# A change to a kernel

A Trainium2 kernel in raw Bass. Each change is traced through the code before it is run; then its result is given, and at the end why.

## The inputs

From the reference program:

~~~python
kernel_name = 'mk_sandwich_d1_jaxref_r4_69f4ca'
~~~

The reference program's inputs, by name, type and shape:

~~~text
L0_attn_x: float32 [32, 512, 256]
L0_attn_Wq: float32 [256, 256]
L0_attn_bq: float32 [256]
L0_attn_Wk: float32 [256, 64]
L0_attn_bk: float32 [64]
L0_attn_Wv: float32 [256, 64]
L0_attn_bv: float32 [64]
L0_attn_Wo: float32 [256, 256]
L0_attn_bo: float32 [256]
L0_ffn_gate_w: float32 [256, 16]
L0_ffn_gate_b: float32 [16]
L0_ffn_shared_wg: float32 [256, 128]
L0_ffn_shared_wu: float32 [256, 128]
L0_ffn_shared_wd: float32 [128, 256]
L0_ffn_experts_wg: float32 [16, 256, 128]
L0_ffn_experts_wu: float32 [16, 256, 128]
L0_ffn_experts_wd: float32 [16, 128, 256]
~~~

## The kernel

This version passes the check below. Parts that the changes do not touch are left out, as marked.

~~~python
from contextlib import ExitStack
import numpy as np
import concourse.bass as bass
from concourse import mybir
F32 = mybir.dt.float32
BF16 = mybir.dt.bfloat16
I32 = mybir.dt.int32
U32 = mybir.dt.uint32
ALU = mybir.AluOpType
ACT = mybir.ActivationFunctionType
AX_X = mybir.AxisListType.X
P = 128
B, T, D = 32, 512, 256
NT = T // P
NC = D // P
H, G, DH = 16, 4, 16
HG = H // G
E, I = 16, 128
# ... lines 19 to 27 left out
SPLIT_AT = EARLY_FINALS = 20
TILES = [(n * T * 2 + E * (P - 1)) // P for n in (SPLIT_AT, B - SPLIT_AT)]
ALL_TILES = sum(TILES)
STRIDE = max(SPLIT_AT, B - SPLIT_AT) * T + P
LIST = E * STRIDE + P
# ... lines 33 to 40 stand in the diff
RSQRT_SEED = float(0x5F3759DF)
MAX_UNITS = [(0, 0, 4, 128, 128), (1, 0, 4, 256, 256), (2, 0, 2, 384, 512), (2, 2, 2, 384, 512),
             (3, 0, 2, 512, 512), (3, 2, 2, 512, 512)]
EXP_UNITS = [(0, h, 1) for h in range(HG)] + [(1, h, 1) for h in range(HG)] + [(2, 0, 2), (2, 2, 2), (3, 0, 4)]
# ... lines 45 to 71 left out
SIDE = {
# ... lines 73 to 105 left out
    "plan_limits": (1, 6),
# ... lines 107 to 120 left out
    order = []
# ... lines 122 to 150 left out
def count_of(steps):
    numbers = {}
    for c in TURNS:
        for _, step, arg, ahead in TURN:
# ... lines 155 to 160 left out
def first_of_tail(steps, numbers):
    return min(numbers[step, arg, c + ahead] for c in (B, B + 1) for _, step, arg, ahead in TURN
               if step in steps and has(step, c + ahead))
D_TAIL = first_of_tail(FOR_DVE, D_NO)
# ... lines 165 to 171 stand in the diff
TAIL_TILES = {(B, 0): [7, 8, 9, 10], (B, 1): list(range(11)), (B, 2): list(range(11)), (B, 3): list(range(11)),
              (B + 1, 0): list(range(11)), (B + 1, 1): list(range(5))}
def tail_tiles():
    slots = [(c, (g, e)) for (c, g), es in TAIL_TILES.items() for e in es]
    return {slot: t for t, slot in enumerate(slots)}
TILE_IN = tail_tiles()
class Pause:
    def __init__(self, eng, cell, zeros=None, done=None):
        self.eng, self.cell, self.zeros, self.done = eng, cell[:, 0:1], zeros, done
    def __call__(self, number=None, later=False):
        if self.done is None:
            self.eng.memset(self.cell, 0.0)
            return
        if later:
            self.eng.wait_ge(self.done, number)
        self.eng.tensor_tensor(self.cell, self.zeros, self.zeros, ALU.add).then_inc(self.done, 1)
class Steps:
    def __init__(self, eng, sem, per):
        self.eng, self.sem, self.per = eng, sem, per
    def begin(self, n):
        self.base, self.c = self.per * n, 0
    def did(self, ins):
        ins.then_inc(self.sem, 1)
        self.c += 1
    def settle(self):
        self.eng.wait_ge(self.sem, self.base + self.c)
# ... lines 198 to 208 left out
def rsqrt_refine(dve, steps, out, work):
    for _ in range(3):
# ... lines 211 to 214 left out
        steps.did(dve.scalar_tensor_tensor(out=out, in0=work[0], scalar=1.5, in1=out, op0=ALU.add, op1=ALU.mult))
# ... lines 216 to 219 left out
def layer(nc, a, out):
    ctx = ExitStack()
    with ctx:
        def sb(name, shape, dt=F32):
            return ctx.enter_context(nc.sbuf_tensor(name, shape, dt))
        def sem(name):
            return ctx.enter_context(nc.semaphore(name))
# ... lines 227 to 231 left out
        sorted_dram = [dram(f"sorted_dram{k}", [LIST, ROW]) for k in range(2)]
        y_dram = dram("y_dram", [2 * TOKENS + ALL_TILES * P, D])
# ... lines 234 to 237 left out
        rope = sb("rope", [P, 4, T])
# ... lines 239 to 242 left out
        wgu = sb("wgu", [P, E + 1, NC, 2 * I])
# ... lines 244 to 248 left out
        before = sb("before", [P, P], BF16)
        ones_bf = sb("ones_bf", [P, P], BF16)
        iota_e = sb("iota_e", [P, E])
# ... lines 252 to 259 stand in the diff
        weights_in = sem("weights_in")
        consts = sem("consts")
        experts_in = sem("experts_in")
# ... lines 263 to 269 stand in the diff
def programs(nc, a, out, v):
    (q_stack_dram, k_stack_dram, h2_dram, sorted_dram) = (
        v[n] for n in ("q_stack_dram", "k_stack_dram", "h2_dram", "sorted_dram"))
    (wq, wkv, bq, bk, rope, wo, bo, gate_w, act_bias, wgu, wd) = (
        v[n] for n in ("wq", "wkv", "bq", "bk", "rope", "wo", "bo", "gate_w", "act_bias", "wgu", "wd"))
    (ident, ident_bf, mask_max, mask_exp, before, ones_bf, iota_e, token) = (
# ... lines 276 to 283 stand in the diff
    with ctx:
        def sb(name, shape, dt=F32):
            return ctx.enter_context(nc.sbuf_tensor(name, shape, dt))
        def psum(name, shape):
            return ctx.enter_context(nc.psum_tensor(name, shape, F32))
        def sem(name):
            return v["keep"].enter_context(nc.semaphore(name))
# ... lines 291 to 316 left out
        h2 = sb("h2", [P, 2, NT, ROW])
# ... lines 318 to 326 left out
        top_at = sb("top_at", [P, NT, 8], U32)
        expert = sb("expert", [P, NT, 2])
# ... lines 329 to 333 left out
        slot = [sb(f"slot{k}", [P, NT, 2], U32) for k in range(2)]
        routed_pos = sb("routed_pos", [P, NT, 2])
        tile_ends, tiles_of, jumps, spare = (sb(n, [P, E]) for n in ("tile_ends", "tiles_of", "jumps", "spare"))
        tiles_i = sb("tiles_i", [P, E], I32)
        past, jumped = sb("past", [P, TQ, E]), sb("jumped", [P, TQ, E])
# ... lines 339 to 371 left out
        plan_steps, planned = sem("plan_steps"), sem("planned")
# ... lines 373 to 376 left out
    block = v["keep"].enter_context(nc.Block())
    @block.sync
    def _(sp):
        tile_turn, rest_of_experts = sync_experts(sp)
        loads = [(wq[:, :, :, :].rearrange("p c o n -> p c (o n)"), a["wq"].rearrange("(c p) n -> p c n", p=P)),
                 (wkv[:, :, :], a["wkv"].rearrange("(c p) n -> p c n", p=P)),
                 (bq[:, :], a["bq"]), (bk[:, :], a["bk"]), (rope[:, :, :], a["rope"])]
# ... lines 384 to 388 left out
        for dst, src in loads:
            sp.dma_start(dst, src).then_inc(weights_in, 16)
        assert len(loads) == N_LOADS
        def load_expert(e):
            if e >= 1:
                sp.wait_ge(doubled, e + 1)
            gate, up, down = (a["eg"][e], a["eu"][e], a["ed"][e]) if e < E else (a["sg"], a["su"], a["sd"])
            sp.dma_start(wgu[:, e, :, 0:I], gate.rearrange("(c p) n -> p c n", p=P)).then_inc(experts_in, 16)
            sp.dma_start(wgu[:, e, :, I:], up.rearrange("(c p) n -> p c n", p=P)).then_inc(experts_in, 16)
            sp.dma_start(wd[:, e, :], down).then_inc(experts_in, 16)
        def store_parts(b, unit):
# ... lines 400 to 404 left out
            for part in range(PARTS):
                if unit < 2:
                    half = slice(unit * DH // 2, (unit + 1) * DH // 2)
                    dst = q_stack_dram[b % 2, Q_BLOCKS[part], half].rearrange("k d h t -> (d h) k t")
# ... lines 409 to 414 left out
                sp.dma_start(dst, src.unsqueeze(1).to_broadcast([src.shape[0], copies, T])) \
# ... lines 416 to 442 left out
        for c in TURNS:
            for at, step, arg, ahead in TURN:
# ... lines 445 to 460 left out
                if at == SIDE["store_q1"] and exists(c + 2):
                    store_parts(c + 2, 1)
                if at == SIDE["store_k"] and exists(c + 2):
# ... lines 464 to 474 stand in the diff
    def _(pool):
        prepare_experts, tile_turn, rest_of_experts = gpsimd_experts(pool)
        pause = Pause(pool, pool_cell, zero_col[0:1, 0:1], paused)
        pool.memset(ident[:, :], 0.0).then_inc(consts, 1)
        pool.memset(ident_bf[:, :], 0.0).then_inc(consts, 1)
        pool.memset(mask_max[:, :], 0.0).then_inc(consts, 1)
        pool.memset(mask_exp[:, :], 0.0).then_inc(consts, 1)
        pool.memset(before[:, :], 0.0).then_inc(consts, 1)
        pool.memset(ones_bf[:, :], 1.0).then_inc(consts, 1)
        pool.memset(zero_col[:, :], 0.0).then_inc(consts, 1)
        pool.memset(counts[:, NT, :], 0.0).then_inc(consts, 1)
        pool.memset(zero_heads[:, :, :], 0.0).then_inc(consts, 1)
        pool.memset(eps[:, :], EPS).then_inc(consts, 1)
        pool.memset(minus_half[:, :], -0.5).then_inc(consts, 1)
        pool.wait_ge(consts, 11)
        for m in (ident, ident_bf):
            pool.affine_select(out=m[:, :], in_=m[:, :], compare_op=ALU.not_equal, fill=1.0, base=0,
                               pattern=[[-1, P]], channel_multiplier=1).then_inc(consts, 1)
        pool.affine_select(out=mask_max[:, :], in_=mask_max[:, :], compare_op=ALU.is_ge, fill=MASKED,
                           base=0, pattern=[[-1, P]], channel_multiplier=1).then_inc(consts, 1)
        pool.affine_select(out=mask_exp[:, :], in_=mask_exp[:, :], compare_op=ALU.is_ge, fill=MASKED,
                           base=0, pattern=[[1, P]], channel_multiplier=-1).then_inc(consts, 1)
        pool.affine_select(out=before[:, :], in_=before[:, :], compare_op=ALU.is_ge, fill=1.0,
                           base=0, pattern=[[-1, P]], channel_multiplier=1).then_inc(consts, 1)
# ... lines 499 to 506 stand in the diff
        pool.iota(token[:, :], pattern=[[P, NT]], base=0, channel_multiplier=1,
                  allow_small_or_imprecise_dtypes=True).then_inc(consts, 1)
        def split(b, unit, stage):
# ... lines 510 to 521 left out
            if stage:
                k = stage - 1
                steps.did(pool.tensor_tensor(parts[k], r, zero_col[0:n, :].to_broadcast([n, T]), ALU.add))
                steps.settle()
                steps.did(pool.tensor_tensor(parts[2] if k == 1 else r, r, parts[k], ALU.subtract))
            elif unit == 0:
                steps.did(pool.tensor_tensor(r, roped_q[:, 0, 0, :], roped_q[:, 1, 1, :], ALU.subtract))
# ... lines 529 to 532 left out
        def split_max(b, pair):
# ... lines 534 to 545 left out
            steps.did(pool.tensor_tensor(negmax_rest[:, :, :], src, parts[0], ALU.subtract))
# ... lines 547 to 549 left out
            steps.did(pool.tensor_tensor(parts[2], negmax_rest[:, :, :], parts[1], ALU.subtract))
            steps.end()
        def root(kind, b, used):
# ... lines 553 to 572 left out
                root_steps_of.settle()
                pool.tensor_tensor(h2_std[:, b, :], var[:, :], out, ALU.mult)
                pool.tensor_tensor(h2_mean[:, b, :], moments[:, kind, :, 0], zero_heads[:, 0, 0:NT], ALU.add)
            root_steps_of.did(pool.tensor_tensor(guess[:, :], moments[:, kind, :, 0], out, ALU.mult))
# ... lines 577 to 590 stand in the diff
                pause(b, b >= 1)
            for k in range(2):
                pool.indirect_dma_start(
                    out=sorted_dram[b // SPLIT_AT][:, :], in_=h2[:, k, j, :], in_offset=None,
                    out_offset=bass.IndirectOffsetOnAxis(ap=slot[b % 2][:, j, k:k + 1], axis=0),
                ).then_inc(scattered[b % 2], 16)
        def divide(b, g):
# ... lines 598 to 601 left out
            pool.tensor_tensor(heads[:, :, g % 2 * DH:(g % 2 + 1) * DH], by_token[:, :, 0:DH],
                               inverse[:, :].unsqueeze(2).to_broadcast([P, T // 32, DH]), ALU.mult) \
                .then_inc(heads_ready, 1)
        root_steps_of = Steps(pool, root_steps, 0)
        root_steps_of.base = root_steps_of.c = 0
        for c in TURNS:
            for at, step, arg, ahead in TURN:
# ... lines 609 to 613 left out
                if step != "side":
                    continue
                if exists(c - 2):
# ... lines 617 to 624 stand in the diff
                    if at == SIDE["root_proj"]:
                        root(LN_PROJ, c - 1, proj_normed)
                    if at == SIDE["root_2"]:
# ... lines 628 to 630 left out
                if exists(c + 2) and c + 2 > 0:
# ... lines 632 to 636 left out
                            split(c + 2, 1, stage)
                    for stage in range(3):
                        if at == SIDE["split2" + "abc"[stage]]:
# ... lines 640 to 646 stand in the diff
    def _(pe):
        tile_turn, rest_of_experts = tensor_experts(pe)
        pe.wait_ge(consts, N_CONSTS)
# ... lines 650 to 691 left out
        def for_dve(step, arg, b):
# ... lines 693 to 696 left out
            if step in ("qe", "kk"):
                if step == "qe" and arg == 0:
                    if b == 0:
                        pe.wait_ge(weights_in, 16 * N_LOADS)
# ... lines 701 to 717 left out
            elif step == "pl":
                part = PLAN_AT.index(b)
                pe.wait_ge(planned, part + 1)
                for w in ((0, 1), (2,))[arg]:
                    for q in range(TQ):
                        at = (w % 2 * TQ + q) * P
                        ins = pe.transpose(ps[:, at:at + P], tile_plan[:, part, w, q:q + 1].to_broadcast([P, P]),
                                           ident[:, :])
            ins.then_inc(d_full, 1)
        def for_act(step, arg, b):
# ... lines 728 to 739 left out
            elif step == "rg":
                pe.wait_ge(doubled, 1)
# ... lines 742 to 760 left out
        for c in TURNS:
            for at, step, arg, ahead in TURN:
                b = c + ahead
                if step == "side" and (c, at) in TILE_IN:
                    tile_turn(TILE_IN[c, at])
# ... lines 766 to 771 left out
                elif step == "P":
                    weigh(b, *arg)
                elif step in FOR_DVE:
# ... lines 775 to 781 stand in the diff
    def _(act):
        tile_turn, rest_of_experts = scalar_experts(act)
        def double_weights(e):
            act.wait_ge(experts_in, 16 * 3 * (e + 1))
            act.activation(wgu[:, e], wgu[:, e], ACT.Copy, scale=2.0).then_inc(doubled, 1)
# ... lines 787 to 824 left out
        def take_v_t(b):
            number = D_NO["kk", 0, b]
            if b == 0:
                act.wait_ge(weights_in, 16 * N_LOADS)
# ... lines 829 to 831 left out
        def normalise(kind, dst, src, b, part, done):
# ... lines 833 to 837 left out
            if part:
                ins.then_inc(done, 1)
        for c in TURNS:
            for at, step, arg, ahead in TURN:
                b = c + ahead
                if step == "side":
                    if c == -3 and at == (3, 10):
                        act.wait_ge(weights_in, 16 * N_LOADS)
                        act.activation(gate_w[:, :, :], gate_w[:, :, :], ACT.Copy, scale=2.0).then_inc(doubled, 1)
# ... lines 847 to 859 left out
                    if (c, at) in TILE_IN:
                        tile_turn(TILE_IN[c, at])
                elif not exists(b):
                    continue
                elif step == "E":
                    exp(b, *arg)
                elif step in FOR_ACT:
# ... lines 867 to 873 stand in the diff
    def _(dve):
        take_plan, split_rows, tile_turn, rest_of_experts = vector_experts(dve)
        pause = Pause(dve, dve_cell)
        dve.memset(ks[KR:P, :, :, :], 1.0).then_inc(stack_ones, 1)
        dve.wait_ge(consts, N_CONSTS)
# ... lines 879 to 899 left out
        def reduce_max(b, g, u):
# ... lines 901 to 907 left out
            dve.tensor_reduce(negmax[:, g // 2, j, at:at + nh], src, AX_X, ALU.max, negate=True) \
                .then_inc(d_taken, 1)
        def take(step, arg, b):
# ... lines 911 to 913 left out
            if step == "qe":
                if arg == 0 and b == 0:
                    dve.wait_ge(weights_in, 16 * N_LOADS)
                if arg == 0 and b >= 1:
                    dve.wait_ge(split_steps, SPLITS * (3 * b - 2) + 1)
                dve.scalar_tensor_tensor(out=roped_q[:, arg, :, :], in0=ps.unsqueeze(1).to_broadcast([P, 2, T]),
                                         scalar=bq[:, arg:arg + 1], in1=rope[:, 0:2, :],
                                         op0=ALU.add, op1=ALU.mult).then_inc(d_taken, 1)
            elif step == "kk":
# ... lines 923 to 925 left out
                for dst, src, k in ((roped_k[:, 0, :], both, 2), (roped_k[even, 1, :], odd, 3)):
                    dve.scalar_tensor_tensor(out=dst, in0=ps[src, :], scalar=bk[src, :], in1=rope[src, k, :],
                                             op0=ALU.add, op1=ALU.mult)
                dve.wait_ge(v_t_ready, b + 1)
                dve.scalar_tensor_tensor(out=roped_k[odd, 1, :], in0=ps[even, :], scalar=bk[even, :],
                                         in1=rope[even, 3, :], op0=ALU.add, op1=ALU.mult).then_inc(d_taken, 1)
            elif step == "op":
                dve.tensor_tensor(proj[:, 2 * arg:2 * arg + 2, :], ps.rearrange("p (j n) -> p j n", j=2),
                                  bo[:, :].unsqueeze(1).to_broadcast([P, 2, D]), ALU.add) \
# ... lines 935 to 963 left out
        def name_choice(b):
# ... lines 965 to 970 left out
            route.did(dve.tensor_copy(expert[:, :, :], top_at[:, :, 0:2]))
            route.did(dve.reciprocal(top_sum[:, :], top_sum[:, :]))
        def weigh_choice(b):
            route.settle()
            for k in range(2):
                route.did(dve.tensor_tensor(h2[:, k, :, D + 1], top[:, :, k], top_sum[:, :], ALU.mult))
                route.did(dve.tensor_scalar(h2[:, k, :, D].bitcast(I32), token[:, :], 2.0, float(k),
                                           ALU.mult, ALU.add))
            for k in range(2):
                route.did(dve.tensor_tensor(onehot[:, :, k, :], iota_e[:, :].unsqueeze(1).to_broadcast([P, NT, E]),
                                           expert[:, :, k].unsqueeze(2).to_broadcast([P, NT, E]),
# ... lines 982 to 985 left out
        def first_split(unit):
# ... lines 987 to 989 left out
            first = Steps(dve, split_steps, 3 * SPLITS)
            first.begin(0)
            first.c = SPLITS * unit
            first.settle()
            if unit == 0:
                dve.wait_ge(d_taken, D_NO["qe", 1, 0] + 1)
                first.did(dve.tensor_tensor(r, roped_q[:, 0, 0, :], roped_q[:, 1, 1, :], ALU.subtract))
            elif unit == 1:
                first.did(dve.tensor_tensor(r, roped_q[:, 0, 1, :], roped_q[:, 1, 0, :], ALU.add))
            else:
                dve.wait_ge(d_taken, D_NO["kk", 0, 0] + 1)
                first.did(dve.tensor_tensor(r, roped_k[:, 0, :], roped_k[:, 1, :], ALU.add))
            for k in range(2):
                first.settle()
                first.did(dve.tensor_copy(parts[k], r))
                first.settle()
                first.did(dve.tensor_tensor(parts[2] if k == 1 else r, r, parts[k], ALU.subtract))
        def count(ps, number, b):
            if b not in (0, SPLIT_AT):
                route.did(dve.tensor_copy(counts[:, 0, :], counts[:, NT, :]))
            else:
                route.did(dve.memset(counts[:, 0, :], 0.0))
            for j in range(NT):
                route.settle()
                route.did(dve.tensor_tensor(counts[:, j + 1, :], counts[:, j, :],
                                           ps[:, (NT + j) * E:(NT + j + 1) * E], ALU.add))
            route.settle()
            dve.tensor_tensor(place[:, :, :], ps[:, 0:NT * E].rearrange("p (j e) -> p j e", j=NT),
                              counts[:, 0:NT, :], ALU.add).then_inc(d_taken, 1)
# ... lines 1019 to 1024 left out
            route.did(dve.tensor_reduce(routed_pos[:, :, :], placed[:, :, :, :], AX_X, ALU.add))
# ... lines 1026 to 1028 left out
            route.did(dve.tensor_scalar(token[:, :], token[:, :], float(T), None, ALU.add))
            route.settle()
            dve.scalar_tensor_tensor(out=slot[b % 2][:, :, :], in0=expert[:, :, :], scalar=float(STRIDE),
# ... lines 1032 to 1034 left out
        plan = Steps(dve, plan_steps, PLAN_STEPS)
        def do(ins):
            plan.did(ins)
            plan.settle()
        def plan_ends(half):
            plan.begin(half)
            do(dve.tensor_scalar(tiles_i[:, :], counts[:, NT, :], float(P - 1), None, ALU.add))
            do(dve.tensor_scalar(tiles_i[:, :], tiles_i[:, :], 7, None, ALU.arith_shift_right))
            do(dve.tensor_copy(tiles_of[:, :], tiles_i[:, :]))
            src, dst = tiles_of, jumps
            for k in (1, 2, 4, 8):
# ... lines 1046 to 1078 stand in the diff
                b = c + ahead
                if step == "side":
                    if c - 2 in (SPLIT_AT - 1, B - 1):
                        if at == SIDE["plan_ends"]:
                            plan_ends((c - 2) // SPLIT_AT)
                        if at == SIDE["plan_tiles"]:
                            plan_tiles((c - 2) // SPLIT_AT)
                        if at == SIDE["plan_limits"]:
                            plan_limits((c - 2) // SPLIT_AT)
# ... lines 1088 to 1120 left out
                    if (c, at) in TILE_IN:
                        tile_turn(TILE_IN[c, at])
# ... lines 1123 to 1130 left out
                elif step in FOR_DVE:
                    take(step, arg, b)
                    if b == 0 and step == "qe" and arg == 1:
                        first_split(0)
# ... lines 1135 to 1147 stand in the diff
    with ctx:
        def sb(name, shape, dt=F32):
            return ctx.enter_context(nc.sbuf_tensor(name, shape, dt))
        def psum(name, shape):
            return ctx.enter_context(nc.psum_tensor(name, shape, F32))
        def sem(name):
            return v["keep"].enter_context(nc.semaphore(name))
        wgu, wd, ident, zero_col, row_no = (v[n] for n in ("wgu", "wd", "ident", "zero_col", "row_no"))
        h2_std, h2_mean, tile_plan = v["h2_std"], v["h2_mean"], v["tile_plan"]
        sorted_dram, y_dram, h2_dram = (v[n] for n in ("sorted_dram", "y_dram", "h2_dram"))
        plan_row = sb("plan_row", [1, 2, 2, TQ * P], I32)
        limits = sb("limits", [P, TQ * P])
        below = sb("below", [P, TQ * P])
        keep = sb("keep", [P, 2, TQ * P], I32)
        aside = sb("aside", [P, 2, TQ * P], I32)
        own_row = sb("own_row", [P, 2, TQ * P])
        rows = sb("rows", [P, RD, ROW])
        rows_t = sb("rows_t", [P, 2, NC, P])
        gate = sb("gate", [P, 2, P])
# ... lines 1167 to 1187 left out
        numbered, kept = sem("numbered"), sem("kept")
# ... lines 1189 to 1209 left out
    def part_of_tile(t):
        return (0, t) if t < TILES[0] else (1, t - TILES[0])
# ... lines 1212 to 1226 left out
    def sync_experts(sp):
        def load_rows(t):
# ... lines 1229 to 1231 left out
                sp.wait_ge(d_taken, D_NO["pl", 0, PLAN_AT[0]] + 1)
            if t == TILES[0]:
                sp.wait_ge(d_taken, D_NO["pl", 0, PLAN_AT[1]] + 1)
# ... lines 1235 to 1242 stand in the diff
                sp.wait_ge(named, t - RD + 1)
            sp.dma_start(rows[:, k, :], sorted_dram[part][bass.ds(at, P), :]).then_inc(rows_loaded[k], 16)
        def load_h2(b):
            if b == 0:
# ... lines 1247 to 1249 left out
                sp.wait_ge(v["gates_exped"], B)
                sp.wait_ge(v["ln_ready"][2], B)
                sp.wait_ge(v["headst_ready"], 2 * B)
                sp.wait_ge(weighed, len(P_NO))
                sp.wait_ge(d_taken, len(D_NO))
                sp.wait_ge(a_taken, len(A_NO))
                sp.wait_ge(kept, 6)
                for i in range(2):
                    sp.wait_ge(v["scattered"][i], 16 * 2 * NT * B // 2)
            if b >= NH:
                sp.wait_ge(x1_back, b - NH + 1)
            sp.dma_start(h2_in[:, b % NH], h2_dram[b].rearrange("(j p) d -> p j d", p=P)) \
                .then_inc(h2_loaded[b % NH], 16)
        def load_y(b):
            if b == 0 or b == SPLIT_AT:
                for k in range(YD):
                    sp.wait_ge(y_stored[k], 16 * stores_of(TILES[0] if b == 0 else ALL_TILES, k))
# ... lines 1267 to 1274 left out
        def turn(t):
            if t == 0:
                for n in range(AHEAD):
                    load_rows(n)
            if t + AHEAD < ALL_TILES:
                load_rows(t + AHEAD)
            if H2_FROM <= t < H2_FROM + 3 * NH and (t - H2_FROM) % 3 == 0:
                load_h2((t - H2_FROM) // 3)
            if Y_FROM <= t < Y_FROM + NY:
                load_y(t - Y_FROM)
            for b, i in final_steps(t):
                if i == 0:
                    if b >= 3:
                        store(b - 3)
                        load_h2(b - 2 + NH - 1)
                if i == 1 and b + NY < EARLY_FINALS:
                    load_y(b + NY)
# ... lines 1292 to 1302 left out
        return turn, rest
    def gpsimd_experts(pool):
        pause = Pause(pool, v["pool_cell"][:, 1:2], zero_col[0:1, 0:1], paused)
        def prepare():
            front_is_free(pool)
            pool.iota(own_row[:, :, :], pattern=[[TILES[0] * P, 2], [P, TQ * P]], base=2 * TOKENS, channel_multiplier=1,
                      allow_small_or_imprecise_dtypes=True).then_inc(numbered, 1)
        def store_y(t):
            k = t % YD
            pool.wait_ge(named, t + 1)
            pool.wait_ge(y_taken, t + 1)
            pause(t, t >= 1)
            pool.indirect_dma_start(
# ... lines 1316 to 1328 stand in the diff
                pool.wait_ge(finished, b - NS + 1)
            pool.tensor_tensor(summed[:, b % NS], y_in[:, b % NY, :, 0, :], y_in[:, b % NY, :, 1, :], ALU.add) \
                .then_inc(pair_added, 1)
        def root(b):
# ... lines 1333 to 1358 left out
            steps.end()
            pool.tensor_tensor(shift[:, b % 2, :], h2_mean[:, b, :], var[:, :], ALU.subtract) \
                .then_inc(norm_ready, 1)
# ... lines 1362 to 1376 stand in the diff
                    root(b - 2)
                if b < B:
                    add_pair(b)
        return prepare, turn, rest
    def tensor_experts(pe):
        expert = {}
# ... lines 1383 to 1387 left out
                ins = pe.transpose(ps_t[:, c * P:(c + 1) * P], rows[:, t % RD, c * P:(c + 1) * P], ident[:, :])
            ins.then_inc(turned, 1)
        def name_expert(t):
# ... lines 1391 to 1397 stand in the diff
                pe.wait_ge(hid_ready, t - 1)
            for c in range(NC):
                ins = pe.matmul(ps_gu[t % 2][:, 0:2 * I], rows_t[:, t % 2, c, :], wgu[:, expert[t], c, :],
# ... lines 1401 to 1407 left out
        def down(t):
# ... lines 1409 to 1411 left out
            pe.matmul(ps_y[t % 2][:, 0:D], hid_t[:, t % 2, :], wd[:, expert[t], :], start=True, stop=True) \
                .then_inc(y_done, 1)
        def s_turn(b):
# ... lines 1415 to 1420 left out
            elif b == EARLY_FINALS:
                pe.wait_ge(turned_out, ALL_TILES)
                pe.wait_ge(hid_t_ready, ALL_TILES)
# ... lines 1424 to 1430 left out
        def s_gates(b):
            pe.wait_ge(s_turned_out, NC * (b + 1))
            if b == EARLY_FINALS:
                pe.wait_ge(hid_ready, ALL_TILES)
            elif b > EARLY_FINALS:
                pe.wait_ge(s_gated, b)
            for c in range(NC):
                ins = pe.matmul(bank_g(b)[:, :], wgu[:, E, c, 0:I], h2t[:, b % 2, c, :],
                                start=(c == 0), stop=(c == NC - 1))
            ins.then_inc(s_gate_done, 1)
        def s_ups(b):
            if b >= 1:
                pe.wait_ge(s_hid_ready, b)
            for c in range(NC):
                ins = pe.matmul(bank_u(b)[:, :], wgu[:, E, c, I:2 * I], h2t[:, b % 2, c, :],
                                start=(c == 0), stop=(c == NC - 1))
            ins.then_inc(s_up_done, 1)
        def s_down(b):
# ... lines 1449 to 1451 left out
            elif b == EARLY_FINALS + 1:
                pe.wait_ge(y_taken, ALL_TILES)
# ... lines 1454 to 1459 left out
        def turn(t):
            if t == 0:
                pe.wait_ge(v["doubled"], E + 2)
                pe.wait_ge(v["experts_in"], 16 * 3 * (E + 1))
                pe.wait_ge(d_taken, D_TAIL)
                pe.wait_ge(a_taken, A_TAIL)
# ... lines 1466 to 1472 stand in the diff
            if t < ALL_TILES:
# ... lines 1474 to 1480 stand in the diff
                    s_turn(b)
                if i == 1:
                    s_gates(b)
                    s_ups(b)
                if i == 2:
                    s_down(b)
# ... lines 1487 to 1497 left out
        return turn, rest
    def scalar_experts(act):
# ... lines 1500 to 1532 left out
                                     bias=shift[:, b % 2, j:j + 1], scale=h2_std[:, b, j:j + 1])
            ins.then_inc(x1_back, 1)
        def turn(t):
# ... lines 1536 to 1542 stand in the diff
            if t < ALL_TILES:
                silu(t)
            for b, i in final_steps(t):
                if i == 0:
                    s_take_turned(b)
                if i == 1:
                    s_silu(b)
                if i == 2 and b >= 1:
                    bring_x1_back(b - 1)
# ... lines 1552 to 1562 left out
        return turn, rest
    def vector_experts(dve):
        pause = Pause(dve, v["dve_cell"][:, 1:2])
        def take_plan(ps, arg, part):
            if arg == 0:
                if part == 0:
                    front_is_free(dve)
                return dve.tensor_copy(plan_row[0:1, part, :, :], ps[0:1, :].rearrange("p (w n) -> p w n", w=2))
            return dve.tensor_copy(limits[:, :], ps[:, 0:TQ * P])
        def split_rows(part):
            done = 3 * part
            dve.wait_ge(d_taken, D_NO["pl", 1, PLAN_AT[part]] + 1)
            dve.tensor_scalar(keep[:, part, :], limits[:, :], row_no[:, 0:1], -1.0, ALU.is_gt, ALU.mult).then_inc(kept, 1)
            dve.tensor_scalar(below[:, :], limits[:, :], row_no[:, 0:1], None, ALU.is_le).then_inc(kept, 1)
            dve.wait_ge(kept, done + 2)
            dve.wait_ge(numbered, 1)
            dve.tensor_tensor(aside[:, part, :], below[:, :], own_row[:, part, :], ALU.mult).then_inc(kept, 1)
            dve.wait_ge(kept, done + 3)
        def multiply(t):
            dve.wait_ge(gated, t + 1)
            if t >= 2:
                dve.wait_ge(hid_turned, t - 1)
            dve.tensor_tensor(hid[:, t % 2, :], ps_gu[t % 2][:, I:2 * I], gate[:, t % 2, :], ALU.mult) \
                .then_inc(hid_ready, 1)
        def name_rows(t):
# ... lines 1588 to 1592 left out
            dve.tensor_tensor(kept_row[:, k:k + 1], rows[:, t % RD, D:D + 1].bitcast(I32),
                              keep[:, part, n:n + 1], ALU.bitwise_and).then_inc(masked, 1)
            dve.wait_ge(masked, t + 1)
            dve.tensor_tensor(to_row[k][:, :], kept_row[:, k:k + 1], aside[:, part, n:n + 1], ALU.bitwise_or) \
# ... lines 1597 to 1610 left out
        def add_shared(b):
            dve.wait_ge(s_done, b + 1)
            dve.wait_ge(pair_added, b + 1)
            for i in range(2):
                halves = slice(2 * i, 2 * i + 2)
                ps = bank_y(b, i)[:, :].rearrange("p (j d) -> p j d", j=2)
                ins = dve.tensor_tensor(summed[:, b % NS, halves], ps, summed[:, b % NS, halves], ALU.add)
# ... lines 1618 to 1630 left out
        def finish(b):
# ... lines 1632 to 1634 left out
            for j in range(NT):
                ins = dve.scalar_tensor_tensor(out=final[:, b % 2, j, :], in0=summed[:, b % NS, j, :],
                                               scalar=rstd[:, b % 2, j:j + 1], in1=x1[:, b % 2, j, :],
                                               op0=ALU.mult, op1=ALU.add)
            ins.then_inc(finished, 1)
# ... lines 1640 to 1646 stand in the diff
                if i == 0 and b >= 2:
                    finish(b - 2)
                if i == 1:
                    s_multiply(b)
                if i == 2:
                    add_shared(b)
                    gather(b)
# ... lines 1654 to 1661 left out
        return take_plan, split_rows, turn, rest
    return sync_experts, gpsimd_experts, tensor_experts, scalar_experts, vector_experts
def kernel(**inputs):
# ... lines 1665 to 1678 left out
    rope = np.stack([cos[nth[:P]] * scale, sin[nth[:P]] * scale, np.tile(cos[k_nth], (2, 1)),
# ... lines 1680 to 1682 left out
    act_bias[:, 1] = np.tile(np.pad(f("ffn_gate_b"), (0, E)), NT)
# ... lines 1684 to 1686 left out
    arrays = {
        "x": f("attn_x"), "wq": f("attn_Wq")[:, q_cols], "wkv": np.concatenate([f("attn_Wk")[:, k_cols], f("attn_Wv")], 1),
        "bq": f("attn_bq")[q_cols].reshape(2, P).T, "bk": np.tile(f("attn_bk")[k_cols], 2).reshape(P, 1),
        "rope": rope, "act_bias": act_bias, "wo": f("attn_Wo")[wo_rows], "bo": f("attn_bo"),
        "gate_w": np.pad(f("ffn_gate_w"), ((0, 0), (0, E))), "eg": f("ffn_experts_wg"), "eu": f("ffn_experts_wu"),
# ... lines 1692 to 1695 left out
    for k in arrays:
        arrays[k] = np.ascontiguousarray(arrays[k])
        ins[k] = nc.dram_tensor(f"in_{k}", arrays[k].shape, F32, kind="ExternalInput").ap()
# ... lines 1699 to 1702 left out
~~~

## The check

Each version is built for the chip and then run in the instruction-level simulator with its race detector on. The run must end, and the outputs must be finite and agree with the reference within bounds. A version can fail by a data race, a semaphore race, a deadlock, NaN or inf, wrong values, a read of memory that it has not written, or a refusal by the build. The simulator fills memory that was never written with NaN and refuses most reads of bytes that still belong to an earlier tile. The race detector takes semaphore waits and drains, with what follows from them, as order. Queue order serves between TensorE's matmuls and transposes, except in the row-tile case below; on another engine it does not order a compute instruction's write after an earlier compute instruction's read, whatever the distance. It also counts as data races, when nothing orders them, two engines on one PSUM bank and 32-partition quadrant, reads included; two matmuls from different row tiles of one tiling mode into one bank and quadrant; and two Pool instructions in which different Q7 cores both read or both write the same 16 partitions, the cores being counted from each operand's start partition. A wait on an engine's compute instruction covers its earlier compute instructions. Most reads of SBUF or PSUM bytes last written under another tensor's name are refused, padding included.

## Change 1, to the kernel above

~~~diff
--- before.py
+++ after.py
@@ -33,8 +33,8 @@
 ROW = D + 2
 TQ = 2
 RD, YD = 8, 8
+NAMED = 4
 AHEAD = 5
-PAD_FROM, PAD_EVERY = 70, 6
 H2_FROM = 140
 Y_FROM = TILES[0] + 5
 NH, NY, NS = 6, 3, 3
@@ -165,7 +165,8 @@
 A_TAIL = first_of_tail(FOR_ACT, A_NO)
 SPLITS = 5
 PER_STORE = 16 * 3 * PARTS
-FINALS_FROM, FINALS_OVER = TILES[0] + 8, ALL_TILES - TILES[0] - 10
+LAST_TURN = ALL_TILES + 2 + 12
+FINALS_FROM, FINALS_OVER = TILES[0] + 8, LAST_TURN - TILES[0] - 9
 def final_steps(t):
     n = 3 * EARLY_FINALS
     return [divmod(s, 3) for s in range(n) if FINALS_FROM + s * FINALS_OVER // n == t]
@@ -252,8 +253,7 @@
         token = sb("token", [P, NT])
         h2_std, h2_mean = sb("h2_std", [P, B, NT]), sb("h2_mean", [P, B, NT])
         tile_no, row_no = sb("tile_no", [P, TQ, E]), sb("row_no", [P, 1])
-        pad_base, pad_at = sb("pad_base", [P, E]), sb("pad_at", [P, 2, E], U32)
-        pad_row = wgu[:, E].rearrange("p c n -> p (c n)")[:, 0:ROW]
+        first_rows = rope[:, :, :].rearrange("p k t -> p (k t)")[:, 0:ROW]
         counts = sb("counts", [P, NT + 1, E])
         pool_cell, dve_cell = sb("pool_cell", [1, 2]), sb("dve_cell", [1, 2])
         zero_col = sb("zero_col", [P, 1])
@@ -263,7 +263,7 @@
         h2_stored = sem("h2_stored")
         doubled = sem("doubled")
         scattered = [sem(f"scattered{k}") for k in range(2)]
-        padded, spare_stored = sem("padded"), sem("spare_stored")
+        lists_begun = sem("lists_begun")
         tile_plan = sb("tile_plan", [P, 2, 3, TQ])
         keep = ctx
         programs(nc, a, out, locals())
@@ -276,8 +276,7 @@
         v[n] for n in ("ident", "ident_bf", "mask_max", "mask_exp", "before", "ones_bf", "iota_e", "token"))
     (h2_std, h2_mean, counts, pool_cell, dve_cell, zero_col, tile_no, row_no) = (
         v[n] for n in ("h2_std", "h2_mean", "counts", "pool_cell", "dve_cell", "zero_col", "tile_no", "row_no"))
-    (pad_base, pad_at, pad_row, padded, spare_stored) = (
-        v[n] for n in ("pad_base", "pad_at", "pad_row", "padded", "spare_stored"))
+    first_rows, lists_begun = v["first_rows"], v["lists_begun"]
     (weights_in, experts_in, consts, h2_stored, doubled, scattered, tile_plan) = (
         v[n] for n in ("weights_in", "experts_in", "consts", "h2_stored", "doubled", "scattered", "tile_plan"))
     ctx = ExitStack()
@@ -464,11 +463,13 @@
                     store_parts(c + 2, 2)
                 if (c, at) in TILE_IN:
                     tile_turn(TILE_IN[c, at])
-            if c == E + 1:
-                sp.wait_ge(doubled, E + 2)
+            if c == -2:
+                sp.wait_ge(weights_in, 16 * N_LOADS)
                 for part in range(2):
-                    sp.dma_start(sorted_dram[part][E * STRIDE:LIST, :], pad_row).then_inc(spare_stored, 16)
-        for t in range(len(TILE_IN), ALL_TILES + 2):
+                    sp.dma_start(sorted_dram[part][0:E * STRIDE, :].rearrange("(e s) d -> s e d", e=E)[0:P],
+                                 first_rows.unsqueeze(1).to_broadcast([P, E, ROW])).then_inc(lists_begun, 16)
+                    sp.dma_start(sorted_dram[part][E * STRIDE:LIST, :], first_rows).then_inc(lists_begun, 16)
+        for t in range(len(TILE_IN), LAST_TURN):
             tile_turn(t)
         rest_of_experts()
     @block.gpsimd
@@ -499,8 +500,6 @@
         pool.iota(iota_e[:, :], pattern=[[1, E]], base=0, channel_multiplier=0,
                   allow_small_or_imprecise_dtypes=True).then_inc(consts, 1)
         pool.iota(tile_no[:, :, :], pattern=[[P, TQ], [0, E]], base=0, channel_multiplier=1,
-                  allow_small_or_imprecise_dtypes=True).then_inc(consts, 1)
-        pool.iota(pad_base[:, :], pattern=[[STRIDE, E]], base=0, channel_multiplier=1,
                   allow_small_or_imprecise_dtypes=True).then_inc(consts, 1)
         pool.iota(row_no[:, :], pattern=[[0, 1]], base=0, channel_multiplier=1,
                   allow_small_or_imprecise_dtypes=True).then_inc(consts, 1)
@@ -577,14 +576,9 @@
             root_steps_of.settle()
             pool.tensor_scalar(shift[:, kind, :], guess[:, :], -1.0, None, ALU.mult).then_inc(ln_ready[kind], 1)
             pool.wait_ge(ln_ready[kind], b + 1)
-        def pad(e):
-            if e == 0:
-                pool.wait_ge(planned, 1)
-                pool.wait_ge(spare_stored, 16 * 2)
-            pool.indirect_dma_start(
-                out=sorted_dram[0][:, :], in_=pad_row, in_offset=None,
-                out_offset=bass.IndirectOffsetOnAxis(ap=pad_at[:, 0, e:e + 1], axis=0)).then_inc(padded, 16)
         def scatter(b, j):
+            if b == 0 and j == 0:
+                pool.wait_ge(lists_begun, 16 * 4)
             if j == 0:
                 pool.wait_ge(slots_ready, b + 1)
                 pool.wait_ge(h2_copied, 16 * (b + 1))
@@ -617,8 +611,6 @@
                     for j in range(NT):
                         if at == SIDE[f"scatter{j}"]:
                             scatter(c - 2, j)
-                if SPLIT_AT + 2 <= c < SPLIT_AT + 10 and at in ((0, 2), (2, 0)):
-                    pad(2 * (c - SPLIT_AT - 2) + at[0] // 2)
                 if (c, at) == (B - 1, (2, 5)):
                     prepare_experts()
                 if exists(c - 1):
@@ -640,7 +632,7 @@
                             split(c + 2, 2, stage)
                 if (c, at) in TILE_IN:
                     tile_turn(TILE_IN[c, at])
-        for t in range(len(TILE_IN), ALL_TILES + 2):
+        for t in range(len(TILE_IN), LAST_TURN):
             tile_turn(t)
         rest_of_experts()
     @block.tensor
@@ -775,7 +767,7 @@
                     for_dve(step, arg, b)
                 elif step in FOR_ACT:
                     for_act(step, arg, b)
-        for t in range(len(TILE_IN), ALL_TILES + 2):
+        for t in range(len(TILE_IN), LAST_TURN):
             tile_turn(t)
         rest_of_experts()
     @block.scalar
@@ -867,7 +859,7 @@
                     take(step, arg, b)
                 elif step == "kk":
                     take_v_t(b)
-        for t in range(len(TILE_IN), ALL_TILES + 2):
+        for t in range(len(TILE_IN), LAST_TURN):
             tile_turn(t)
         rest_of_experts()
     @block.vector
@@ -1046,33 +1038,43 @@
                 plan.did(dve.tensor_copy(dst[:, 0:k], src[:, 0:k]))
                 do(dve.tensor_tensor(dst[:, k:E], src[:, k:E], src[:, 0:E - k], ALU.add))
                 src, dst = dst, tile_ends if dst is jumps else jumps
-            do(dve.tensor_tensor(pad_at[:, half, :], counts[:, NT, :], pad_base[:, :], ALU.add))
             do(dve.tensor_tensor(spare[:, :], tile_ends[:, :], tiles_of[:, :], ALU.subtract))
             do(dve.scalar_tensor_tensor(out=spare[:, :], in0=spare[:, :], scalar=float(P),
                                         in1=counts[:, NT, :], op0=ALU.mult, op1=ALU.add))
         def plan_tiles(half):
+            expert_of, first, valid, real, moved = (tile_plan[:, half, 0, :], tile_plan[:, half, 1, :], tile_plan[:, half, 2, :],
+                                                    jumped[:, :, 0], jumped[:, :, 1])
             do(dve.tensor_tensor(past[:, :, :], tile_no[:, :, :],
                                  tile_ends[:, :].unsqueeze(1).to_broadcast([P, TQ, E]), ALU.is_ge))
-            do(dve.tensor_reduce(tile_plan[:, half, 0, :], past[:, :, 0:E - 1], AX_X, ALU.add))
-            do(dve.tensor_scalar(jumps[:, :], tiles_of[:, :], -float(P), float(STRIDE), ALU.mult, ALU.add))
-            do(dve.tensor_tensor(jumped[:, :, :], past[:, :, :],
-                                 jumps[:, :].unsqueeze(1).to_broadcast([P, TQ, E]), ALU.mult))
-            do(dve.tensor_reduce(tile_plan[:, half, 1, :], jumped[:, :, 0:E - 1], AX_X, ALU.add))
-            do(dve.scalar_tensor_tensor(out=tile_plan[:, half, 1, :], in0=tile_no[:, :, 0], scalar=float(P),
-                                        in1=tile_plan[:, half, 1, :], op0=ALU.mult, op1=ALU.add))
-            do(dve.tensor_scalar(jumped[:, :, 0], past[:, :, E - 1], -1.0, 1.0, ALU.mult, ALU.add))
-            do(dve.tensor_tensor(tile_plan[:, half, 1, :], tile_plan[:, half, 1, :], jumped[:, :, 0], ALU.mult))
-            do(dve.scalar_tensor_tensor(out=tile_plan[:, half, 1, :], in0=past[:, :, E - 1], scalar=float(E * STRIDE),
-                                        in1=tile_plan[:, half, 1, :], op0=ALU.mult, op1=ALU.add))
-        def plan_limits(half):
+            do(dve.tensor_reduce(expert_of, past[:, :, 0:E - 1], AX_X, ALU.add))
             do(dve.tensor_tensor(jumps[:, 0:E - 1], spare[:, 1:E], spare[:, 0:E - 1], ALU.subtract))
             do(dve.tensor_tensor(jumped[:, :, 0:E - 1], past[:, :, 0:E - 1],
                                  jumps[:, 0:E - 1].unsqueeze(1).to_broadcast([P, TQ, E - 1]), ALU.mult))
-            do(dve.tensor_reduce(tile_plan[:, half, 2, :], jumped[:, :, 0:E - 1], AX_X, ALU.add))
-            do(dve.scalar_tensor_tensor(out=tile_plan[:, half, 2, :], in0=tile_no[:, :, 0], scalar=-float(P),
-                                        in1=tile_plan[:, half, 2, :], op0=ALU.mult, op1=ALU.add))
-            dve.tensor_scalar(tile_plan[:, half, 2, :], tile_plan[:, half, 2, :], spare[:, 0:1], None, ALU.add) \
-                .then_inc(planned, 1)
+            do(dve.tensor_reduce(valid, jumped[:, :, 0:E - 1], AX_X, ALU.add))
+            do(dve.scalar_tensor_tensor(out=valid, in0=tile_no[:, :, 0], scalar=-float(P), in1=valid,
+                                        op0=ALU.mult, op1=ALU.add))
+            do(dve.tensor_scalar(valid, valid, spare[:, 0:1], None, ALU.add))
+            do(dve.tensor_scalar(jumps[:, :], tiles_of[:, :], float(P), None, ALU.mult))
+            do(dve.tensor_tensor(jumped[:, :, :], past[:, :, :],
+                                 jumps[:, :].unsqueeze(1).to_broadcast([P, TQ, E]), ALU.mult))
+        def plan_limits(half):
+            expert_of, first, valid, real, moved = (tile_plan[:, half, 0, :], tile_plan[:, half, 1, :], tile_plan[:, half, 2, :],
+                                                    jumped[:, :, 0], jumped[:, :, 1])
+            do(dve.tensor_reduce(first, jumped[:, :, 0:E - 1], AX_X, ALU.add))
+            do(dve.scalar_tensor_tensor(out=first, in0=tile_no[:, :, 0], scalar=float(P), in1=first,
+                                        op0=ALU.mult, op1=ALU.subtract))
+            do(dve.tensor_scalar(real, past[:, :, E - 1], -1.0, 1.0, ALU.mult, ALU.add))
+            do(dve.tensor_scalar(moved, valid, -1.0, float(P), ALU.mult, ALU.add))
+            do(dve.tensor_scalar(moved, moved, 0.0, None, ALU.max))
+            do(dve.tensor_tensor(moved, moved, first, ALU.min))
+            do(dve.tensor_tensor(moved, moved, real, ALU.mult))
+            plan.did(dve.tensor_tensor(valid, valid, moved, ALU.add))
+            do(dve.tensor_tensor(first, first, moved, ALU.subtract))
+            do(dve.scalar_tensor_tensor(out=first, in0=expert_of, scalar=float(STRIDE), in1=first,
+                                        op0=ALU.mult, op1=ALU.add))
+            do(dve.tensor_tensor(first, first, real, ALU.mult))
+            dve.scalar_tensor_tensor(out=first, in0=past[:, :, E - 1], scalar=float(E * STRIDE), in1=first,
+                                     op0=ALU.mult, op1=ALU.add).then_inc(planned, 1)
             plan.end()
         for c in TURNS:
             for at, step, arg, ahead in TURN:
@@ -1135,13 +1137,13 @@
                     if b == 0 and step == "kk":
                         first_split(1)
                         first_split(2)
-        for t in range(len(TILE_IN), ALL_TILES + 2):
+        for t in range(len(TILE_IN), LAST_TURN):
             tile_turn(t)
         rest_of_experts()
-PLAN_STEPS = 3 + 8 + 3 + 9 + 4
+PLAN_STEPS = 3 + 8 + 2 + 9 + 11
 ROUTE_STEPS = (1 + NT + NT + 1 + 2 + 4 + 2
                + 1 + NT + 2 + 1 + 1)
-N_CONSTS = 21
+N_CONSTS = 20
 N_LOADS = 9
 def expert_phases(nc, a, out, v):
     ctx = ExitStack()
@@ -1235,8 +1237,6 @@
             if n == 0:
                 for i in range(2):
                     sp.wait_ge(v["scattered"][i], 16 * 2 * NT * (SPLIT_AT, B)[part] // 2)
-                sp.wait_ge(v["padded"], 16 * (part + 1) * E)
-                sp.wait_ge(v["spare_stored"], 16 * 2)
             at = sp.value_load(plan_row[0:1, part, 1, n:n + 1], min_val=0, max_val=LIST - P)
             if t >= RD:
                 sp.wait_ge(y_taken, t - RD + 1)
@@ -1316,13 +1316,6 @@
                 out=y_dram[:, :], in_=ysb[:, k, :], in_offset=None,
                 out_offset=bass.IndirectOffsetOnAxis(ap=to_row[k][:, 0:1].bitcast(U32), axis=0),
             ).then_inc(y_stored[k], 16)
-        def pad(e):
-            if e == 0:
-                pool.wait_ge(v["planned"], 2)
-            pool.indirect_dma_start(
-                out=sorted_dram[1][:, :], in_=v["pad_row"], in_offset=None,
-                out_offset=bass.IndirectOffsetOnAxis(ap=v["pad_at"][:, 1, e:e + 1], axis=0),
-            ).then_inc(v["padded"], 16)
         def add_pair(b):
             pool.wait_ge(y_loaded[b % NY], 16 * (b // NY + 1))
             if b >= NS:
@@ -1362,15 +1355,12 @@
         def turn(t):
             if 3 <= t < ALL_TILES + 3:
                 store_y(t - 3)
-            if t >= PAD_FROM and t < PAD_FROM + PAD_EVERY * E and (t - PAD_FROM) % PAD_EVERY == 0:
-                pad((t - PAD_FROM) // PAD_EVERY)
             for b, i in final_steps(t):
                 if i == 0:
                     add_pair(b)
                 if i == 1 and b >= 1:
                     root(b - 1)
         def rest():
-            turn(ALL_TILES + 2)
             root(EARLY_FINALS - 1)
             for b in range(EARLY_FINALS, B + 2):
                 if b - 2 >= EARLY_FINALS:
@@ -1391,7 +1381,11 @@
             part, n = part_of_tile(t)
             if n == 0:
                 pe.wait_ge(d_taken, D_NO["pl", 0, PLAN_AT[part]] + 1)
-            expert[t] = pe.value_load(plan_row[0:1, part, 0, n:n + 1], min_val=0, max_val=E - 1)
+            if n % NAMED == 0:
+                many = min(NAMED, TILES[part] - n)
+                _, named_now = nc.values_load_multi_w_load_instructions(
+                    plan_row[0:1, part, 0, n:n + many], engines=(mybir.EngineType.PE,), min_val=0, max_val=E - 1)
+                expert.update(zip(range(t, t + many), named_now))
         def gate_up(t):
             pe.wait_ge(turned_out, t + 1)
             if t >= 2:
@@ -1466,7 +1460,7 @@
                 pe.wait_ge(sums_taken, G * B)
                 turn_rows(0)
                 name_expert(0)
-            if t >= 2:
+            if 2 <= t < ALL_TILES + 2:
                 turn_hidden(t - 2)
             if t + 1 < ALL_TILES:
                 turn_rows(t + 1)
@@ -1474,7 +1468,7 @@
                 gate_up(t)
             if t + 1 < ALL_TILES:
                 name_expert(t + 1)
-            if t >= 2:
+            if 2 <= t < ALL_TILES + 2:
                 down(t - 2)
             for b, i in final_steps(t):
                 if i == 0:
@@ -1536,7 +1530,7 @@
             if t == 0:
                 front_is_free(act)
                 take_turned(0)
-            if t >= 2:
+            if 2 <= t < ALL_TILES + 2:
                 take_hidden(t - 2)
             if t + 1 < ALL_TILES:
                 take_turned(t + 1)
@@ -1640,7 +1634,7 @@
         def turn(t):
             if t < ALL_TILES:
                 multiply(t)
-            if t >= 2:
+            if 2 <= t < ALL_TILES + 2:
                 name_rows(t - 2)
                 take_y(t - 2)
             for b, i in final_steps(t):
~~~

### Trace

1. Hunks in order.
- Constants: `NAMED = 4`, `LAST_TURN = ALL_TILES + 14`, new `FINALS_OVER`; `PAD_FROM`, `PAD_EVERY` removed.
- `pad_base`, `pad_at`, `pad_row`, `padded`, `spare_stored` removed; `first_rows` (columns 0:258 of `rope`) and semaphore `lists_begun` added.
- SP at `c == -2`: waits `weights_in`, four DMAs into `sorted_dram[part]`, each +16 on `lists_begun`.
- All five engines loop to `LAST_TURN`.
- Pool: `pad_base` iota and both `pad` functions removed; `scatter(0, 0)` waits `lists_begun >= 64`; `turn(ALL_TILES + 2)` dropped from `rest`.
- DVE: `plan_tiles`, `plan_limits` rewritten over `tile_plan`, `jumps`, `jumped`, `past`, `spare`; `PLAN_STEPS`, `N_CONSTS = 20`.
- `load_rows`: waits on `padded`, `spare_stored` removed.
- PE `name_expert`: four values per load. PE, ACT, DVE turns guarded by `t < ALL_TILES + 2`.

2. Numbers. TILES[0] = (20480 + 2032) // 128 = 175; TILES[1] = (12288 + 2032) // 128 = 111; ALL_TILES = 286; STRIDE = 10368; LIST = 166016; LAST_TURN = 300. FINALS_FROM = 183, FINALS_OVER = 116; last step s = 59 lands at 183 + 6844 // 60 = 297, inside `range(..., 300)`. All 60 steps are still issued, in the same order.

3. `N_CONSTS`. Eleven memsets, five `affine_select`, four iotas (`iota_e`, `tile_no`, `row_no`, `token`): 20. Matches.

4. `PLAN_STEPS` = 33. `plan_ends`: 3 + 4×2 + 2 = 13. `plan_tiles`: is_ge, reduce, subtract, mult, reduce, stt, add, mult, mult = 9. `plan_limits`: seven `do`, one `plan.did`, three `do` = 11; the last instruction raises `planned`. 13 + 9 + 11 = 33, so half 1 begins at base 33.

5. DVE hazards inside the plan. `real` and `moved` are `jumped[:, :, 0]` and `[:, :, 1]`, overwritten after the reduce into `first` has read `jumped`; that reduce is a `do`, so it is settled. `jumps` is rewritten only after the settled mult that read it. The unsettled `plan.did(valid + moved)` is followed by `first - moved`: both only read `moved`, they write different slices, and the next settle counts both. The `planned` instruction reads `first` after a settle. Half 1 overwrites `past`, which the unsettled `planned` instruction of half 0 read: `plan.end()` is not printed; beyond it, PE waits `planned >= 1` for "pl", raises `d_full`, and DVE's take follows, before turn 33. Operands are fp32 SBUF from partition 0; `max`, `min`, `subtract` are plain ALU ops.

6. Plan values. `valid` = spare[e] − 128·tile = count_e − 128·m for local tile m. `first` = 128·tile − Σ past·tiles_of·128 = 128·m. `moved` = min(max(128 − valid, 0), first)·real. Count 300, m = 2: valid 44, first 256, moved 84; the tile becomes rows 172..299 with valid 128, all scattered rows. Count 50, m = 0: moved 0, rows 0..127, valid 50; rows 50..127 come from the new fill. Count 200, m = 1: valid 72, moved 56, rows 72..199. Tiles past the end: real 0, `first` = E·STRIDE, the spare region; valid = spare[15] − 128·tile ≤ 0 since tile ≥ tile_ends[15], so every row goes `aside`. Largest `at` is 165888 = LIST − P, within `max_val`. No loaded row is unwritten.

7. Consequence of `moved` for `y_dram`. With count 300, tile m = 1 covers rows 128..255 and tile m = 2 rows 172..299; rows 172..255 are kept in both (`keep` true as limit ≥ 128 > row). `name_rows` takes the destination from column D of the row, so `store_y(t)` and `store_y(t + 1)` both write the same `y_dram` rows 2·token + k. Values agree. Are the two DMAs ordered? Printed waits of `store_y`: `named >= t + 1`, `y_taken >= t + 1`, `pause`. The DMAs raise `y_stored[t % 8]` and `y_stored[(t + 1) % 8]`. `pause` orders Pool compute instructions only. A chain from `y_stored` through DVE exists at best for slot reuse, eight tiles back; those lines (1588–1610) are left out, and `k = t % YD` points to distance 8, not 1. The Trainium skill, "DMA: Bandwidth & Descriptors", states that two DMAs on one queue are not ordered and only the completion semaphore gives order. Part 0 holds 20480 rows over 16 experts, so some expert exceeds 128 rows, and a count that is not a multiple of 128 gives the overlap. How does this differ from existing scatters? Earlier, kept rows were unique and `own_row` gave each discarded row its own address, so unordered stores touched disjoint rows. A detector treating the whole `y_dram[:, :]` as written would already fail the passing version, so it goes by actual rows or not at all for indirect writes. By actual rows, this is a write-write overlap with nothing between: a data race.

8. New fill DMAs. Source `first_rows` is `rope`, written by a load counted in `weights_in`; `sp.wait_ge(weights_in, 144)` is the full count of nine loads, and the view keeps the name `rope`. Later accesses shown are DVE reads. Destination: "(e s) d -> s e d" `[0:P]` names rows e·10368 + 0..127 once each; shape [128, 16, 258] equals the broadcast source; a source may repeat. 2048 runs over 16 engines is far below 65,535. `lists_begun` is waited at 64, the total of four. Whether `TURNS` contains −2 is not printed; `c == -3` appears on ACT, and b = 0 work needs `c + 2 == 0`.

9. Order fill → scatter → load. Pool waits `lists_begun >= 64` before its first indirect DMA, so every scatter, both lists, is issued later. `load_rows` waits `scattered[i]` at full counts, which follow from that wait; the dropped `padded`/`spare_stored` waits are covered transitively. The dropped Pool `planned` waits guarded only `pad_at`. The dropped `sp.wait_ge(doubled, E + 2)` guarded `pad_row`; PE keeps its own at `t == 0`.

10. Filler content. cos·scale values, finite; column D is masked to 0 by `keep` and replaced by `aside`; results go to rows above 2·TOKENS.

11. `name_expert`. n = 0, 4, …, 172 with `many` 3 at 172; part 1 restarts at t = 175, last n = 108, `many` 3. Indices stay under TQ·P = 256, written by `take_plan` and waited at n == 0. The Trainium skill does not say how many registers PE has for four live values.

12. Extended turns. Pool's guard `t < 289` issues `store_y(285)` at t = 288, now inside the loop. SP at final step b, i == 0 waits on `finish(b - 3)` data and `x1_back`, produced at earlier steps on every engine's identical schedule. `s_turn(20)` waits `turned_out >= 286`, reached by turn 287. No cycle appears.

13. Forecast. Counts, plan arithmetic, fill and loop bounds close. The one fault found is step 7: consecutive `store_y` DMAs write identical `y_dram` rows on different semaphores without an ordering wait, on practically every expert. The values are equal, so no wrong result follows, and the version would pass if indirect writes escape the detector. A build refusal of the four-value load would come earlier but is unsupported by the printed lines. A data race is expected.

Verdict before the run: it fails with a data race (chance of passing: 40 in 100).

### Result

The version failed with a data race.

~~~text
RaceCondition: Single-core race (core 0)
WRITE(y_dram) without proper synchronization with prior op WRITE(y_dram) that updates y_stored4 to 112, but this WRITE only waited on y_stored4 >= 96. Both are SDMA packets (numbered per (queue, engine) ring, over the whole run, in the order their producers registered them): prior is packet #308 on SWDGE queue 0 (qPoolDynamic) engine 9; current is packet #309 on SWDGE queue 0 (qPoolDynamic) engine 0: different SDMA engines of one queue, and nothing but a waited semaphore orders packets across engines. Remedy: wait the earlier DMA's semaphore before issuing the later one, or keep every packet o [cut]
Prior Instruction I-11350 :  PL DMACopy out=[dt.float32@y_dram_set:[[256, 69376], [1, 256]]] in=[dt.float32@ysb_set+1024:[[2048, 128], [1, 256]], dt.uint32@to_row4_set:[[1, 128], [1, 1]], R[Pool_last_index_11348]] queue=qPoolDynamic mode=Copy oob_is_err=True cce_op=AluOpType.bypass single_packet=False ant_dge_precooked=False  update:S[y_stored4]+=16
Current Instruction I-11357 :  PL DMACopy out=[dt.float32@y_dram_set:[[256, 69376], [1, 256]]] in=[dt.float32@ysb_set+1280:[[2048, 128], [1, 256]], dt.uint32@to_row5_set:[[1, 128], [1, 1]], R[Pool_last_index_11355]] queue=qPoolDynamic mode=Copy oob_is_err=True cce_op=AluOpType.bypass single_packet=False ant_dge_precooked=False  update:S[y_stored5]+=16
~~~

## Trying a fix

Step 7 found this. `y_stored4` at 112 (16·7) is `store_y(52)`; the current write, using `ysb`/`to_row5`, is `store_y(53)`, on another engine. Only adjacent tiles overlap, since `moved` stays below 128. Repair: wait for the previous store's full count; masking duplicates would need another plan column.

~~~diff
--- before.py
+++ after.py
@@ -1312,4 +1312,6 @@
             pool.wait_ge(named, t + 1)
             pool.wait_ge(y_taken, t + 1)
+            if t >= 1:
+                pool.wait_ge(y_stored[(t - 1) % YD], 16 * ((t - 1) // YD + 1))
             pause(t, t >= 1)
             pool.indirect_dma_start(
~~~

For t = 53 the new wait is `y_stored[4] >= 112`, the value the message names, so the first store has landed before the second is issued. The next increment of that semaphore comes from a store issued by Pool after the wait, so no semaphore race or cycle arises. Tiles two apart never share kept rows. The remaining risk is a second fault in left-out lines or the longer finals schedule that this race hid. Chance of passing: 84 in 100.

The patched version passed the check.

The run confirms that waiting for the previous store's full count orders the overlapping writes; the patched version was not run on a chip. The patch cures the fault but adds more order than needed: every store after the first waits, moved tile or not, so consecutive stores no longer overlap. The keep mask is another place to mend, and "masking duplicates would need another plan column" is false. A moved tile's final `valid` is always 128, so the limits column could carry `-moved` for such a tile and 0 for tiles past the end. `split_rows` would then have to keep the rows from `moved` on where the limit is negative.

## Why change 1 failed

The Trainium skill, "DMA: Bandwidth & Descriptors", gives the rule: nothing orders DMAs across the engines, and only a waited completion semaphore does. `store_y` is the same code as in the passing kernel. There, disjoint destinations protected it: each kept list row was in one tile, and `own_row` gave every other row an address of its own.

On a chip the change's overlapping writes are unordered too; both likely carry equal values (not run).

The trace in hindsight. Step 7 decided it and holds: the overlap 172..255 recounts, and the reported pair is adjacent stores on different semaphores. The failing run settles that the detector tracks indirect writes to `y_dram`, that the semaphore had been waited only to the count of the store eight tiles earlier, and that the four-value load of step 11 builds. The passing run gives no sign of a second fault behind the race. Step 11's "four live values" is false: `name_expert(t + 1)` loads up to four while `down` still needs `expert[t - 2]` to `expert[t]`, so up to seven are live. Steps resting on left-out lines or a guess: 5 (`plan.end()`), 7 (the `name_rows` waits), 8 (`TURNS` containing −2), 12 (schedules), and "values agree" in 7 and its repetition in 13, which no run tested alone. The forecast's doubt, that indirect writes might escape the detector, is answered by the message.

To carry over. When a change shifts tile windows so that they overlap and results go out by DMA, work one uneven count by hand and check that the keep mask leaves each destination row to one tile. Otherwise DMAs whose destinations overlap need to be ordered, for instance by a wait on the earlier completion semaphore before the later one is issued.
